# A change to a kernel

A Trainium2 kernel in raw Bass. Each change is traced through the code before it is run; then its result is given, and at the end why.

## The inputs

From the reference program:

~~~python
kernel_name = 'mk_metaformer_d1_conv_nchw384_r2_16ce35'
~~~

The reference program's inputs, by name, type and shape:

~~~text
x: float32 [16, 192, 32, 32]
L0_conv_temperature: float32 [8, 1, 1]
L0_conv_qkv_w: float32 [576, 192]
L0_conv_qkv_b: float32 [576]
L0_conv_proj_w: float32 [192, 192]
L0_conv_proj_b: float32 [192]
L0_ffn_gate_w: float32 [192, 4]
L0_ffn_gate_b: float32 [4]
L0_ffn_w1: float32 [4, 192, 768]
L0_ffn_b1: float32 [4, 768]
L0_ffn_w2: float32 [4, 768, 192]
L0_ffn_b2: float32 [4, 192]
~~~

## The kernel

This version passes the check below. Parts that the changes do not touch are left out, as marked.

~~~python
from contextlib import ExitStack
import concourse.bass as bass
from concourse import mybir
F32 = mybir.dt.float32
F16 = mybir.dt.float16
I32 = mybir.dt.int32
ALU = mybir.AluOpType
ACT = mybir.ActivationFunctionType
AX = mybir.AxisListType
B, C, NTOK = 16, 192, 1024
NH, HD = 8, 24
P = 128
HC = C // 2
NT = NTOK // P
HALF = 512
QKV = 3 * C
QCOLS = QKV // 2
NE, HID = 4, 4 * C
WJ = (QKV + C) // HC
PROJ = QKV + NE
WCOLS = PROJ + C + NE
WSCALE = 64.0
OSCALE = 16.0
NK = HID // P
PAIRS = [(a, b) for a in range(NE) for b in range(a + 1, NE)]
NPAIR = len(PAIRS)
# ... lines 27 to 35 left out
WPIECES = 5
WUNIT = 12
EXP_RANGE = 60.0
KROWS = 4 * HD
REP_Q, REP_K = 16 * 4, 16 * 6
SROWS = KROWS + 2
# ... lines 42 to 50 stand in the diff
LN1_EPS, LN2_EPS, NORM_EPS = 1e-6, 1e-5, 1e-12
MAGIC = 1597463007.0
PRODUCTS = [(0, 0, P), (1, 1, P), (2, 2, P), (0, 3, P), (1, 4, P)]
class Steps:
    def __init__(self, eng, sem, base=0):
        self.eng, self.sem, self.base, self.n = eng, sem, base, 0
# ... lines 57 to 62 left out
    def now(self, ins):
        self.wait(self.mark(ins))
# ... lines 65 to 73 left out
def mean_and_var(eng, steps, stats, mean, var, t, eps, done=None):
# ... lines 75 to 81 left out
    last = eng.tensor_tensor(var, var, t, ALU.add)
    if done is None:
        steps.now(last)
    else:
        last.then_inc(done, 1)
class Mlp:
    def __init__(self, nc, ctx):
        def sb(name, shape, dt=F32):
            return ctx.enter_context(nc.sbuf_tensor(name, shape, dt))
# ... lines 91 to 93 left out
        self.s_bl = ctx.enter_context(nc.semaphore("m_b_load"))
        self.s_load = ctx.enter_context(nc.semaphore("m_w_load"))
        self.s_split = ctx.enter_context(nc.semaphore("m_w_split"))
        self.s_pack = ctx.enter_context(nc.semaphore("m_w_pack"))
        self.rows = nc.dram_tensor("sorted_rows", [NPAIR * CAP, ROW], F32, kind="Internal").ap()
        self.pack = nc.dram_tensor("expert_pack", [NE, P, PACK], F32, kind="Internal").ap()
        self.y_tokens = nc.dram_tensor("y_tokens", [B * NTOK + TROWS, C], F32, kind="Internal").ap()
    def stage(self, nc, ctx):
        def sb(name, shape, dt=F32):
            return ctx.enter_context(nc.sbuf_tensor(name, shape, dt))
# ... lines 104 to 110 left out
        nqk, nsplit = 2 * QKRING * 2 * C, QRING * 4 * C
        self.qk = heads[:, 0:nqk].bitcast(F32).rearrange("p (t h d) -> p t h d", t=QKRING, h=2 * NH)
# ... lines 113 to 117 left out
        self.x_in = tokens[0:HC, 0:2 * NTOK].rearrange("p (k n) -> p k n", k=2)
        self.x_tok = tokens[:, 2 * NTOK:].rearrange("p (t c) -> p t c", t=NT)
        self.stage_g = sb("stage_g", [P, 3, NE])
        self.half_g = sb("half_g", [HC, 2, NE])
        self.half_b = sb("half_b", [HC, 2])
        self.bias_g = sb("bias_g", [P, NE])
    def load_small(self, dma, proj_b, gate_w, gate_b):
        for s, (lo, hi) in enumerate(((0, P), (P, C), (64, C))):
# ... lines 126 to 128 left out
        for k in range(2):
            dma(self.half_b[:, k:k + 1], proj_b[k * HC:(k + 1) * HC].rearrange("(r a) -> r a", a=1)).then_inc(self.s_bl, 16)
# ... lines 131 to 144 left out
    def load_expert(self, sp, e, w1, w2):
        for s, (lo, hi, at) in enumerate(((0, P, 0), (P, C, 0), (64, C, 0))):
            sp.dma_start(self.stage1[at:at + hi - lo, s, :], w1[e, lo:hi, :]).then_inc(self.s_load, 16)
        sp.dma_start(self.stage1[64:P, 1, :], w1[e, 0:64, :]).then_inc(self.s_load, 16)
        sp.dma_start(self.stage2[:, :, :], w2[e].rearrange("(k p) c -> p k c", p=P)).then_inc(self.s_load, 16)
    def split_piece(self, dve, e, i):
# ... lines 151 to 153 left out
        if i < 2:
            dst, src = ((w1[:, e, 0:3, :], a[:, :, :]), (w2[:, e, 0, :, :], b[:, :, :]))[i]
            dve.tensor_scalar(dst, src, WSCALE, None, ALU.mult).then_inc(self.s_split, 1)
# ... lines 157 to 164 left out
        dve.scalar_tensor_tensor(lo, src, WSCALE, hi, ALU.mult, ALU.subtract).then_inc(self.s_split, 1)
def post_order():
    out = []
    for r in range(NT + 2):
        out += [(k, r - lag) for lag, k in enumerate("abc") if 0 <= r - lag < NT]
# ... lines 170 to 177 left out
              "place": 46, "put": (47, 48, 49, 50, 51, 52, 53, 54)}
TABLE_AT, GX_AT = 48, 63
def unit_jobs(post_units):
    jobs = {u: [] for u in range(UNITS)}
    for t, u in enumerate(X_UNITS):
        jobs[u].append(("x", t))
    jobs[ROUNDS[0] - 1].append(("n", 0))
    for r, u in enumerate(ROUNDS):
        if r < NT:
            jobs[u].append(("u", r))
            jobs[u + 1].append(("v", r))
        if r >= 2:
            jobs[u + 1].append(("q", r - 2))
        if r + 1 < NT:
            jobs[u + 2].append(("n", r + 1))
    for job, u in zip(post_order(), post_units):
        jobs[u].append(job)
    jobs[EARLY_ROUTE["place"]].append(("r", 0))
    jobs[LATE_ROUTE["place"]].append(("r", 1))
    jobs[TABLE_AT].append(("z", 0))
    return jobs
# ... lines 199 to 205 left out
def has_post(img):
    return not isinstance(img, int) or img >= 1
def routes(img):
    out = []
    if not isinstance(img, int) or 2 <= img < B:
        out.append((EARLY_ROUTE, img - 1))
    if isinstance(img, int) and img >= B - 1:
        out.append((LATE_ROUTE, img))
    return out
def jobs_at(img, u):
    late = isinstance(img, int) and img >= B - 1
    early = not isinstance(img, int) or 2 <= img < B
    runs = {"a": has_post(img), "b": has_post(img), "c": has_post(img), "z": isinstance(img, int) and img == B}
    return [(k, t) for k, t in (LATE_JOBS if late else JOBS)[u]
            if ((early, late)[t] if k == "r" else runs.get(k, has_pre(img)))]
def jobs_of(img):
    return [j for u in range(UNITS) for j in jobs_at(img, u)]
def on_scalar(img, kind):
    if isinstance(img, int) and img == -1:
        return kind in "qn"
    if isinstance(img, int) and img == B:
        return kind == "b"
    return kind in "qn"
def count(img, jobs, scalar=None):
    return sum(scalar is None or on_scalar(img, k) == scalar for k, _ in jobs)
def jobs_before(img, scalar=None):
    if isinstance(img, int):
        return sum(count(i, jobs_of(i), scalar) for i in range(-1, img))
    return jobs_before(3, scalar) + count(3, jobs_of(3), scalar) * (img - 3)
def attention_phase(nc, ctx, mlp, mlp_args, x, temp, qkv_w, qkv_b, proj_w, proj_b, x1_tokens):
    def sb(name, shape, dt=F32):
        return ctx.enter_context(nc.sbuf_tensor(name, shape, dt))
    def sem(name):
        return ctx.enter_context(nc.semaphore(name))
    x_img = x.rearrange("b (k c) h w -> b c k (h w)", k=2)
    mlp.stage(nc, ctx)
    ident, ident16 = mlp.ident, mlp.ident16
    ones = sb("ones", [P, P])
# ... lines 244 to 246 left out
    bias_qkv = sb("bias_qkv", [P, QKV])
# ... lines 248 to 263 left out
    qk, qk_split = mlp.qk, mlp.qk_split
    heads_t = mlp.heads_t
    qk_sq = sb("qk_sq", [P, 2 * NH, HD])
# ... lines 267 to 269 left out
    v_aug = sb("v_aug", [P, 2, NT, NH, 32])
    stacks = [mlp.stacks_even, sb("stacks_odd", [SROWS, 2, NH, NTOK], F16)]
    o_sb = sb("o_sb", [P, 2, 2, NTOK])
# ... lines 273 to 279 left out
    bias_gx = sb("bias_gx", [HC, 2, NE])
    const_gx = sb("const_gx", [P, NE])
    gx = sb("gx", [P, NT, NE])
# ... lines 283 to 308 left out
    index = sb("index", [P, NT], I32)
# ... lines 310 to 318 left out
    last_row = sb("last_row", [P, NPAIR])
    flat = sb("probs", [P, PRING * NTOK])
    probs = flat[:, :].rearrange("p (r n) -> p r n", r=PRING)
    tile_d, tile_in, tile_v = (flat[:, i * NTOK:i * NTOK + NTILE * NPAIR].rearrange("p (i c) -> p i c", c=NPAIR) for i in range(3))
    tile_row, tile_a, tile_b = (flat[:, (3 + i) * NTOK:(3 + i) * NTOK + NTILE] for i in range(3))
    nsrc = WJ * 2 * C
# ... lines 325 to 332 stand in the diff
    s_filled = sem("s_filled")
    s_wg = sem("s_wg")
    s_wgc = sem("s_wgc")
    s_scatter = [sem("s_scatter_low"), sem("s_scatter_high")]
    s_carry = sem("s_carry")
    s_wload = sem("s_wload")
# ... lines 339 to 346 left out
    with nc.Block() as block:
        @block.sync
        def _(sp):
            wv = qkv_w.rearrange("(j r) c -> r j c", r=HC)
            wp = proj_w.rearrange("(j r) c -> r j c", r=HC)
# ... lines 352 to 356 left out
            sp.dma_start(bias_qkv[:, :], qkv_b.rearrange("(a n) -> a n", a=1).to_broadcast([P, QKV])).then_inc(s_bload, 16)
            sp.dma_start(bias_proj[:, :], proj_b.rearrange("(a n) -> a n", a=1).to_broadcast([P, C])).then_inc(s_bload, 16)
            sp.wait_ge(s_const, 6)
            for stack in stacks:
# ... lines 361 to 368 left out
        def _(act):
# ... lines 370 to 372 left out
            for stack in stacks:
# ... lines 374 to 378 left out
        def _(pool):
# ... lines 380 to 386 left out
            own.now(pool.memset(v_aug[:, :, :, :, HD:HD + 1], 1.0 / OSCALE))
            own.now(pool.memset(v_aug[:, :, :, :, HD + 1:32], 0.0))
            own.now(pool.memset(ones[:, :], 1.0))
# ... lines 390 to 403 left out
            for c, (a, b) in enumerate(PAIRS):
# ... lines 405 to 416 left out
        def _(pe):
# ... lines 418 to 420 left out
            for s, lo in ((0, 0), (1, P), (2, 64)):
                for j in range(0, WJ, 4):
                    if n >= 2:
                        pe.wait_ge(s_wt_free, n - 1)
                    for i in range(4):
                        mm = pe.transpose(ps_m[:, n % 2, i * HC:(i + 1) * HC], w_src[:, j + i, lo:lo + P], ident[0:HC, 0:HC])
                    mm.then_inc(s_wt, 1)
# ... lines 428 to 430 left out
            for k in range(2):
                mm = pe.matmul(ps_s[:, 0, 0, 0:NE], ones[0:HC, :], mlp.half_g[:, k, :], start=(k == 0), stop=(k == 1))
            mm.then_inc(s_wg, 1)
            pe.wait_ge(s_wgc, 1)
            for s, lo in ((0, 0), (1, P), (2, 64)):
                for k in range(2):
                    mm = pe.matmul(ps_s[:, (s + 1) // 2, (s + 1) % 2, 0:NE], w_src[:, WJ - 2 + k, lo:lo + P],
# ... lines 438 to 444 stand in the diff
            st = Steps(dve, s_setup)
            dve.wait_ge(s_temps, 16)
            st.mark(dve.memset(minus_half[:, :], -0.5))
            st.mark(dve.memset(temps16[:, 0:NH], 1.0))
            st.mark(dve.tensor_copy(temps16[:, NH:2 * NH], temps[:, :]))
            st.now(dve.tensor_scalar(shift[:, 0, :], temps[:, :], -1.0, None, ALU.mult))
            st.now(dve.tensor_tensor(shift[:, 1, :], shift[:, 0, :], temps[:, :], ALU.max))
            st.now(dve.tensor_scalar(shift[:, 0, :], shift[:, 1, :], -EXP_RANGE, 0.0, ALU.add, ALU.max))
            st.now(dve.tensor_scalar(shift[:, 1, :], shift[:, 0, :], -1.0, None, ALU.mult))
            st.now(dve.tensor_copy(shift_hi[:, :], shift[:, 1, :]))
            st.now(dve.tensor_tensor(shift[:, 1, :], shift[:, 1, :], shift_hi[:, :], ALU.subtract))
            st.now(dve.tensor_tensor(shift[:, 0, :], shift_hi[:, :], shift[:, 1, :], ALU.subtract))
# ... lines 457 to 460 left out
            for s in range(3):
                for j in range(0, WJ, 4):
                    dve.wait_ge(s_wt, n + 1)
                    lo, hi = j * HC, (j + 4) * HC
                    if hi <= QKV:
                        mm = dve.tensor_scalar(w_f32[:, s, lo:hi], ps_m[:, n % 2, 0:hi - lo], WSCALE, None, ALU.mult)
                    else:
                        dve.tensor_scalar(w_f32[:, s, lo:QKV], ps_m[:, n % 2, 0:QKV - lo], WSCALE, None, ALU.mult)
                        mm = dve.tensor_scalar(w_f32[:, s, PROJ:PROJ + C], ps_m[:, n % 2, QKV - lo:hi - lo], WSCALE, None,
                                               ALU.mult)
                    mm.then_inc(s_wt_free, 1)
                    n += 1
            dve.wait_ge(s_wg, 1)
            st.now(dve.tensor_scalar(mean_g[:, :], ps_s[:, 0, 0, 0:NE], 1.0 / C, None, ALU.mult))
            st.now(dve.tensor_tensor(mlp.stage_g[:, :, :], mlp.stage_g[:, :, :],
                                     mean_g[:, :].unsqueeze(1).to_broadcast([P, 3, NE]), ALU.subtract))
            st.now(dve.tensor_tensor(mlp.half_g[:, :, :], mlp.half_g[:, :, :],
                                     mean_g[0:HC, :].unsqueeze(1).to_broadcast([HC, 2, NE]), ALU.subtract))
            dve.tensor_tensor(bias_gx[:, :, :], mlp.half_g[:, :, :],
                              mlp.half_b[:, :].unsqueeze(2).to_broadcast([HC, 2, NE]), ALU.mult).then_inc(s_wgc, 1)
            st.now(dve.tensor_scalar(w_f32[:, :, QKV:PROJ], mlp.stage_g[:, :, :], WSCALE, None, ALU.mult))
            for s in range(3):
                dve.wait_ge(s_wg, 2 + s)
# ... lines 484 to 490 stand in the diff
            st.now(dve.tensor_tensor(w_all[0:64, 4, :], w_f32[0:64, 1, :], w_all[0:64, 1, :], ALU.subtract))
            st.now(dve.memset(w_all[64:P, 4, :], 0.0))
            dve.wait_ge(s_bload, 32)
    s_job = sem("s_job")
    s_job_done = sem("s_job_done")
# ... lines 496 to 498 left out
    s_rep_q, s_rep_k = ([sem(f"s_rep_{kind}{r}") for r in range(2)] for kind in "qk")
    s_scores = sem("s_scores")
    s_probs = sem("s_probs")
    s_pv = sem("s_pv")
    s_o = sem("s_o")
# ... lines 504 to 519 left out
    s_table = sem("s_table")
    def wait_taken(eng, img, job):
        n = job if isinstance(job, int) else jobs_of(img).index(job)
        if n < 0:
            img, n = img - 1, n + len(jobs_of(img - 1))
        scalar = on_scalar(img, jobs_of(img)[n][0])
# ... lines 526 to 535 stand in the diff
        for j in range(2):
            for at in (0, 2 * HD):
                sp.dma_start(stacks[nxt][at:at + 2 * HD, 0, j:NH:2, cols],
                             heads_t[2 * HD * j:2 * HD * (j + 1), r, 0:half, :]).then_inc(s_rep_q[r], 16)
        for j in range(2):
            for at, lo, n in ((0, 0, 2 * HD), (2 * HD, HD, HD), (3 * HD, 0, HD)):
                lo += 2 * HD * j
                sp.dma_start(stacks[nxt][at:at + n, 1, j:NH:2, cols],
                             heads_t[lo:lo + n, r, half:NH, :]).then_inc(s_rep_k[r], 16)
    def sp_image(sp, img, par):
        if not isinstance(img, int) or img + 2 < B:
            sp.wait_ge(s_job, jobs_before(img) + jobs_of(img).index(("x", NT - 1)) + 1)
            nxt = img + 2 if isinstance(img, int) else (img + 2) % B
            sp.dma_start(x_in[:, :, :], x_img[nxt]).then_inc(s_x, 16)
        if has_pre(img):
            for pair in range(NT // 2):
                wait_taken(sp, img, ("q", 2 * pair + 1))
                place_heads(sp, 1 - par, pair)
        if isinstance(img, int) and img == B - 1:
            sp.wait_ge(s_job, jobs_before(B - 1))
            sp.wait_ge(s_x, 16 * (B + 1))
            sp.wait_ge(s_xn, NT * B)
            sp.wait_ge(s_res, NT // 2 * B)
            for e in range(NE):
                if e:
                    sp.wait_ge(mlp.s_split, WPIECES * e)
                mlp.load_expert(sp, e, mlp_args[2], mlp_args[4])
                if e:
# ... lines 564 to 594 stand in the diff
            mm = pe.matmul(out, rows_t[0:rows, c, :], w_all[0:rows, w, cols], start=(i == 0), stop=(i == 4))
        return mm
    def pe_job(pe, img, par, n, job):
        kind, t = job
        bank = job_bank(img, par, n)
        if isinstance(img, int) and img == B and n == 2:
            pe.wait_ge(s_probs, UNITS * B)
# ... lines 602 to 609 stand in the diff
            if t == 0:
                pe.wait_ge(s_x, 16 * (img + 2))
            for k in range(2):
                mm = pe.transpose(bank[:, k * HC:(k + 1) * HC], x_in[:, k, tile], ident[0:HC, 0:HC])
        elif kind == "n":
            pe.wait_ge(s_xn, npre + t + 1)
            b16 = bank.bitcast(F16)
            for k in range(3):
                mm = pe.transpose(b16[:, k * P:(k + 1) * P], xn_split[:, t % 2, k * P:(k + 1) * P], ident16[:, :])
        elif kind in "uv":
            if kind == "u":
                wait_taken(pe, img, ("n", t))
            off = QCOLS * "uv".index(kind)
            end = off + QCOLS + NE * "uv".index(kind)
            mm = products(pe, bank[:, 0:end - off], xn_t[:, t % 2, :, :], slice(off, end))
        elif kind == "q":
            pe.wait_ge(s_qk, npre + t + 1)
            b16 = bank.bitcast(F16)
            for h in range(NH):
                mm = pe.transpose(b16[0:KROWS, h * P:(h + 1) * P],
                                  qk_split[:, t % QRING, 2 * h:2 * h + 2, :].rearrange("p h n -> p (h n)"), ident16[:, :])
        elif kind == "a":
            if t == 0:
                pe.wait_ge(s_o, 4 * img)
            for g in range(2):
                mm = pe.transpose(bank[:, g * P:(g + 1) * P], o_sb[:, 1 - par, g, tile], ident[:, :])
        elif kind == "b":
            pe.wait_ge(s_o_lo, NT * (img - 1) + t + 1)
            b16 = bank.bitcast(F16)
            for k in range(3):
                mm = pe.transpose(b16[:, k * P:(k + 1) * P], o_split[:, t % 2, k * P:(k + 1) * P], ident16[:, :])
        elif kind == "r":
            pe.wait_ge(s_count, routes(img)[-1 if t else 0][1])
            pe.matmul(bank[:, 0:NPAIR], before16[:, :], counts[:, 0:NPAIR], start=True, stop=False)
            mm = pe.matmul(bank[:, 0:NPAIR], ones16[:, :], counts[:, NPAIR:2 * NPAIR], start=False, stop=True)
        elif kind == "z":
            pe.wait_ge(s_carry, B + 1)
            mm = pe.matmul(bank[:, 0:NPAIR], ones16[:, :], counts[:, NPAIR:2 * NPAIR], start=True, stop=True)
        else:
            wait_taken(pe, img, ("b", t))
            mm = products(pe, bank[:, 0:C + NE], o_t[:, t % 2, :, :], slice(PROJ, WCOLS))
        mm.then_inc(s_job, 1)
    def pe_image(pe, img, par, attend=True):
        n = 0
# ... lines 654 to 663 stand in the diff
    def act_image(act, img, par, attend=True):
        n = 0
        for u in range(UNITS):
            if attend:
                act.wait_ge(s_scores, UNITS * img + u + 1)
                if not (isinstance(img, int) and UNITS * img + u < PRING):
                    act.wait_ge(s_pv, PVS * img + 2 * ((u - PRING) // GH) + 2)
                act.activation(probs[:, u % PRING, :], ps_s[:, u % 2, :, :].rearrange("p f n -> p (f n)"),
                               ACT.Exp).then_inc(s_probs, 1)
            for at, number in routes(img):
                if u == at["exp"]:
                    act.wait_ge(s_logit, number)
                    act.activation(expo[:, :, :], logits[:, :, :], ACT.Exp).then_inc(s_exp, 1)
            for kind, t in jobs_at(img, u):
                scalar, bank = on_scalar(img, kind), job_bank(img, par, n)
                if scalar:
                    act.wait_ge(s_job, jobs_before(img) + n + 1)
                if scalar and kind in "nb":
                    act.activation((xn_t if kind == "n" else o_t)[:, t % 2, :, :].rearrange("p k n -> p (k n)"),
                                   bank.bitcast(F16)[:, 0:3 * P], ACT.Copy).then_inc(s_job_act, 1)
                elif scalar:
                    pair = t // 2
                    if t % 2 == 0 and not (isinstance(img, int) and img == -1 and pair < 2):
                        for sem_r, step in ((s_rep_q[pair % 2], REP_Q), (s_rep_k[pair % 2], REP_K)):
                            act.wait_ge(sem_r, step * (2 * (img + 1) + pair // 2))
                    act.activation(heads_t[:, pair % 2, :, t % 2 * P:(t % 2 + 1) * P],
                                   bank.bitcast(F16)[0:KROWS, :].rearrange("p (h n) -> p h n", h=NH),
# ... lines 691 to 698 stand in the diff
        bank = job_bank(img, par, n)
        dve.wait_ge(s_job, jobs_before(img) + n + 1)
        if not (isinstance(img, int) and img == -1 and n == 0):
            dve.wait_ge(s_job_done, done)
        nxt = 1 - par
        if kind == "x":
            if t % 2 == 0 and not (isinstance(img, int) and img == -1):
                dve.wait_ge(s_res, NT // 2 * img + t // 2 + 1)
            dve.bn_stats(stats[:, t, :], bank[:, 0:C])
            dve.tensor_copy(x_tok[:, t, :], bank[:, 0:C]).then_inc(s_job_done, 1)
        elif kind == "u":
            if not (isinstance(img, int) and img == -1 and t < QKRING):
                dve.wait_ge(s_qk, NT * (img + 1) + t + 1 - QKRING)
            dve.scalar_tensor_tensor(qk[:, t % QKRING, :, :].rearrange("p h d -> p (h d)")[:, 0:QCOLS], bank[:, 0:QCOLS],
                                     1.0 / WSCALE, bias_qkv[:, 0:QCOLS], ALU.mult, ALU.add).then_inc(s_job_done, 1)
        elif kind == "v":
            dve.tensor_scalar(gx[:, t, :], bank[:, QCOLS:QCOLS + NE], 1.0 / WSCALE, None, ALU.mult)
            dve.scalar_tensor_tensor(v_aug[:, nxt, t, :, 0:HD], bank[:, HC:HC + C].rearrange("p (h d) -> p h d", d=HD),
                                     1.0 / WSCALE, bias_qkv[:, 2 * C:QKV].rearrange("p (h d) -> p h d", d=HD),
                                     ALU.mult, ALU.add)
            dve.scalar_tensor_tensor(qk[:, t % QKRING, :, :].rearrange("p h d -> p (h d)")[:, QCOLS:2 * C], bank[:, 0:HC],
                                     1.0 / WSCALE, bias_qkv[:, QCOLS:2 * C], ALU.mult, ALU.add).then_inc(s_job_done, 1)
        elif kind == "a":
            o = bank[:, 0:2 * P].rearrange("p (h d) -> p h d", d=32)
            post.now(dve.reciprocal(o_rec[:, :], o[:, :, HD]))
            if t >= 2:
                dve.wait_ge(s_o_lo, NT * (img - 1) + t - 1)
            elif not (isinstance(img, int) and img == 1):
                dve.wait_ge(s_o_lo, NT * (img - 1))
            rec = o_rec[:, :].unsqueeze(2).to_broadcast([P, NH, HD])
            hi = o_split[:, t % 2, 0:C]
            dve.tensor_tensor(o_norm[:, t % 2, :].rearrange("p (h d) -> p h d", d=HD), o[:, :, 0:HD], rec, ALU.mult)
            dve.tensor_tensor(hi.rearrange("p (h d) -> p h d", d=HD), o[:, :, 0:HD], rec,
                              ALU.mult).then_inc(s_job_done, 1)
        elif kind == "b":
            dve.tensor_copy(o_t[:, t % 2, :, :].rearrange("p k n -> p (k n)"),
                            bank.bitcast(F16)[:, 0:3 * P]).then_inc(s_job_done, 1)
        elif kind == "r":
            route.now(dve.tensor_tensor(place[:, :], bank[:, 0:NPAIR], pair_base[:, :], ALU.add))
# ... lines 738 to 743 left out
            dve.tensor_reduce(index_f[:, :], spot[:, :, :], AX.X, ALU.add).then_inc(s_job_done, 1)
            dve.wait_ge(s_job_done, done + 1)
            for half in s_scatter:
                dve.wait_ge(half, 8 * NT * routes(img)[-1 if t else 0][1])
            dve.tensor_copy(index[:, :], index_f[:, :]).then_inc(s_index, 1)
        elif kind == "z":
            tile_table(dve, bank, route)
        else:
# ... lines 752 to 755 left out
            scale = 1.0 / (WSCALE * OSCALE)
            dve.scalar_tensor_tensor(dots[:, t, :], bank[:, C:C + NE], scale, gx_res[:, nxt, t, :], ALU.mult, ALU.add)
            dve.scalar_tensor_tensor(rows_x1[:, t, :], bank[:, 0:C], scale, x_res[:, nxt, t, :],
                                     ALU.mult, ALU.add).then_inc(s_job_done, 1)
# ... lines 760 to 814 left out
    def tile_table(dve, bank, route):
        by_tile = lambda v: v.unsqueeze(1).to_broadcast([P, NTILE, NPAIR])
        number = iota_t[:, :].unsqueeze(2).to_broadcast([P, NTILE, NPAIR])
        dve.tensor_copy(held[:, :], bank[:, 0:NPAIR]).then_inc(s_job_done, 1)
        dve.wait_ge(s_job_done, jobs_before(B, False) + count(B, jobs_of(B), False))
# ... lines 820 to 824 left out
        route.now(dve.tensor_tensor_scan(tile_end[:, :], ones[:, 0:NPAIR], ntile[:, :], 0.0, ALU.mult, ALU.add))
# ... lines 826 to 834 left out
        for i, v in enumerate((tile_a, tile_b)):
# ... lines 836 to 838 left out
        for i, v in enumerate((tile_row, tile_a, tile_b)):
            dve.tensor_copy(mlp.table[:, i, :], v).then_inc(s_table, 1)
        dve.wait_ge(s_table, 3)
    def split_rows(dve, img, t, pre):
# ... lines 843 to 845 left out
            dve.wait_ge(s_xn, NT * (img + 1) + t)
        if t >= 2:
            wait_taken(dve, img, ("n", t - 2))
        pre.now(dve.tensor_scalar(xn[:, :], x_tok[:, t, :], mean[:, t:t + 1], rstd[:, t:t + 1],
                                  ALU.subtract, ALU.mult))
        pre.now(dve.tensor_copy(xn_split[:, t % 2, 0:C], xn[:, :]))
        dve.tensor_tensor(xn_split[:, t % 2, C:2 * C], xn[:, :], xn_split[:, t % 2, 0:C],
                          ALU.subtract).then_inc(s_xn, 1)
    def head_norms(dve, img, t, pre):
        wait_taken(dve, img, ("v", t))
        if not (isinstance(img, int) and img == -1 and t == 0):
            dve.wait_ge(s_sumsq, NT * (img + 1) + t)
        pre.now(dve.tensor_tensor(qk_sq[:, :, :], qk[:, t % QKRING, :, :], qk[:, t % QKRING, :, :], ALU.mult))
        dve.tensor_reduce(sumsq[:, t, :], qk_sq[:, :, :], AX.X, ALU.add).then_inc(s_sumsq, 1)
    def split_heads(dve, img, t, pre, part):
        high, low = (qk_split[:, t % QRING, :, i * HD:(i + 1) * HD] for i in range(2))
        if part == 0:
            dve.wait_ge(s_inv, NT * (img + 1) + t + 1)
            pre.now(dve.scalar_tensor_tensor(scale16[:, :], inv_norm[:, t, :], 1.0 / NORM_EPS, temps16[:, :],
                                             ALU.min, ALU.mult))
            pre.now(dve.tensor_tensor(qk[:, t % QKRING, :, :], scale16[:, :].unsqueeze(2).to_broadcast([P, 2 * NH, HD]),
                                      qk[:, t % QKRING, :, :], ALU.mult))
        elif part == 1:
            if t >= QRING:
                wait_taken(dve, img, ("q", t - QRING))
            pre.now(dve.tensor_copy(high, qk[:, t % QKRING, :, :]))
        else:
            dve.tensor_tensor(low, qk[:, t % QKRING, :, :], high, ALU.subtract).then_inc(s_qk, 1)
    def keep_input(pool, img, par, i):
        wait_taken(pool, img, ("c", 2 * i + 1) if has_post(img) else ("x", 2 * i + 1))
# ... lines 876 to 878 left out
    def pool_image(pool, img, par):
        for u in range(UNITS):
            for at, number in routes(img):
                if u == at["rstd"]:
                    pool.wait_ge(s_var2, number)
                    pool.tensor_tensor(rows_rstd, var2[:, :], minus_half[:, 0:NT], ALU.pow).then_inc(s_rstd2, 1)
                if u == at["put"][0]:
# ... lines 886 to 888 left out
                if u in at["put"]:
                    t = at["put"].index(u)
                    pool.indirect_dma_start(mlp.rows[:, :], bass.IndirectOffsetOnAxis(ap=index[:, t:t + 1], axis=0),
                                            rows[:, t, :], None).then_inc(s_scatter[2 * t // NT], 16)
            if has_pre(img) and has_post(img):
# ... lines 894 to 899 left out
            for kind, t in jobs_at(img, u):
                if kind == "a":
# ... lines 902 to 904 left out
            if has_pre(img) and u - 1 in ROUNDS[:NT]:
                t = ROUNDS.index(u - 1)
                pool.wait_ge(s_sumsq, NT * (img + 1) + t + 1)
                pool.tensor_tensor(inv_norm[:, t, :], sumsq[:, t, :], minus_half[:, :], ALU.pow).then_inc(s_inv, 1)
        if has_pre(img):
            for i in range(NT // 2 - 1 if has_post(img) else 0, NT // 2):
                keep_input(pool, img, par, i)
    def dve_image(dve, img, par, attend=True):
        n = 0
        pre = Steps(dve, s_pre, PRE_STEPS * (img + 1))
        post = Steps(dve, s_post, POST_STEPS * (img - 1))
        route = Steps(dve, s_route, ROUTE_STEPS * (routes(img)[0][1] - 1) if routes(img) else 0)
        if has_pre(img) and not (isinstance(img, int) and img == -1):
# ... lines 918 to 927 stand in the diff
                n += 1
            if isinstance(img, int) and img == B - 1 and WUNIT <= u and (u % WUNIT) < WPIECES and u // WUNIT <= NE:
                if u == WUNIT:
                    dve.wait_ge(s_probs, UNITS * (B - 1))
                    dve.wait_ge(s_sumsq, NT * B)
                    dve.wait_ge(s_qk, NT * B)
                    for r in range(2):
                        dve.wait_ge(s_rep_q[r], 2 * REP_Q * B)
                        dve.wait_ge(s_rep_k[r], 2 * REP_K * B)
                    dve.wait_ge(s_job, jobs_before(B - 1))
                mlp.split_piece(dve, u // WUNIT - 1, u % WUNIT)
            for at, number in routes(img):
                for stage, step in (("stats", row_stats), ("logits", row_logits), ("ranks", row_ranks), ("gates", row_gates),
                                    ("classes", row_classes), ("pairs", row_pairs)):
                    if u == at[stage]:
                        step(dve, number, route)
            if has_pre(img):
                if u == GX_AT:
                    wait_taken(dve, img, ("c" if has_post(img) else "v", NT - 1))
                    pre.now(dve.tensor_tensor(std[:, :], var[:, :], rstd[:, :], ALU.mult))
                    pre.now(dve.tensor_tensor(gx[:, :, :], gx[:, :, :], std[:, :].unsqueeze(2).to_broadcast([P, NT, NE]),
                                              ALU.mult))
                    pre.now(dve.tensor_tensor(gx_res[:, 1 - par, :, :], gx[:, :, :],
                                              const_gx[:, :].unsqueeze(1).to_broadcast([P, NT, NE]), ALU.add))
# ... lines 952 to 961 left out
                if v in (0, 2, 3) and 0 < r <= NT:
                    split_heads(dve, img, r - 1, pre, (0, 2, 3).index(v))
                if v == 3 and 0 <= r and r + 2 < NT:
                    split_rows(dve, img, r + 2, pre)
        if has_post(img):
# ... lines 967 to 971 left out
    with nc.Block() as block:
        @block.sync
        def _(sp):
# ... lines 975 to 985 left out
        def _(pe):
            pe_image(pe, -1, 1, attend=False)
# ... lines 988 to 994 left out
            pe_image(pe, B, 0, attend=False)
        @block.scalar
        def _(act):
            act_image(act, -1, 1, attend=False)
# ... lines 999 to 1005 left out
            act_image(act, B, 0, attend=False)
        @block.gpsimd
        def _(pool):
# ... lines 1009 to 1020 left out
        def _(dve):
            dve_image(dve, -1, 1, attend=False)
# ... lines 1023 to 1029 left out
            dve_image(dve, B, 0, attend=False)
STEPS = 2 * NK
LAG = 2
HBUF, HSPLIT = 3, 4
# ... lines 1034 to 1036 left out
OUT_BUFS, OUT_BANKS = 4, 8
def mlp_phase(nc, ctx, mlp, x1_tokens, out):
# ... lines 1039 to 1042 left out
def expert_stage(nc, ctx, mlp):
    def sb(name, shape, dt=F32):
        return ctx.enter_context(nc.sbuf_tensor(name, shape, dt))
    def sem(name):
        return ctx.enter_context(nc.semaphore(name))
# ... lines 1048 to 1059 left out
    ps_h = ctx.enter_context(nc.psum_tensor("ps_h", [P, HBUF, TROWS], F32))
    ps_y = ctx.enter_context(nc.psum_tensor("ps_y", [P, 2, 2, 512], F32))
    ps_j = ctx.enter_context(nc.psum_tensor("ps_j", [P, 512], F32))
# ... lines 1063 to 1065 left out
    s_job = sem("m_job")
    s_job_done = sem("m_job_done")
# ... lines 1068 to 1101 left out
    def first_product(pe, tile, par, n):
        slot, k = n // NK, n % NK
        if n == 0:
            pe.wait_ge(s_job_done, SLOT * (tile + 1))
# ... lines 1106 to 1109 left out
        for i, (c, w, rows_k) in enumerate(PRODUCTS):
            mm = pe.matmul(ps_h[:, n % HBUF, :], w1(par, slot, w, k), xn_t[0:rows_k, par, c, :],
                           start=(i == 0), stop=(i == 4))
        mm.then_inc(s_w1, 1)
    def second_product(pe, tile, par, n):
# ... lines 1115 to 1118 left out
        for t in range(SLOT):
            y = ps_y[:, slot, t // 2, (t % 2) * C:(t % 2 + 1) * C]
            tok = slice(t * P, (t + 1) * P)
            for i, (hp, wp) in enumerate(((0, 0), (0, 1), (1, 0))):
                mm = pe.matmul(y, h_split[:, n % HSPLIT, hp, tok], w2(par, slot, wp, k),
                               start=(k == 0 and i == 0 and t % 2 == 0), stop=(k == NK - 1 and i == 2),
                               skip_group_check=True)
        mm.then_inc(s_w2, 1)
    def transposes(pe, tile, t):
        if t == 0:
            pe.wait_ge(s_xn, tile + 2)
        if not (isinstance(tile, int) and tile == -1 and t == 0):
            pe.wait_ge(s_job_done, SLOT * (tile + 1) + t)
        b16 = ps_j[:, :].bitcast(F16)
        for k in range(3):
            mm = pe.transpose(b16[:, k * P:(k + 1) * P], xn_split[:, t, k * P:(k + 1) * P], ident16[:, :])
        mm.then_inc(s_job, 1)
    def pe_tile(pe, tile, par, main=True):
        for n in range(STEPS):
# ... lines 1138 to 1141 left out
            elif n < LAG and has_last(tile):
# ... lines 1143 to 1145 left out
    def act_tile(act, tile, par):
        for n in range(STEPS):
# ... lines 1148 to 1151 left out
            act.activation(h_split[:, n % HSPLIT, 0, :], ps_h[:, n % HBUF, :], ACT.Gelu, bias=bias1(par, slot, k),
                           scale=1.0 / WSCALE)
            if not (isinstance(tile, int) and STEPS * tile + n < HBUF):
                act.wait_ge(s_h, STEPS * tile + n - HBUF + 1)
            act.activation(h_f32[:, n % HBUF, :], ps_h[:, n % HBUF, :], ACT.Gelu, bias=bias1(par, slot, k),
                           scale=1.0 / WSCALE).then_inc(s_gelu, 1)
# ... lines 1158 to 1164 left out
    def pool_tile(pool, tile, par, main=True):
# ... lines 1166 to 1188 left out
    def start_acc(dve, tile, nxt, pre):
        for slot in range(2):
            dve.wait_ge(s_pack[nxt][slot], loaded(tile + 1))
        for slot in range(2):
            for t in range(SLOT):
                ins = dve.scalar_tensor_tensor(acc[:, nxt, t, :], bias2(nxt, slot), rows[:, nxt, t, GATE + slot:GATE + slot + 1],
                                               acc[:, nxt, t, :] if slot else rows[:, nxt, t, 0:C], ALU.mult, ALU.add)
# ... lines 1196 to 1201 left out
    def dve_tile(dve, tile, par, main=True):
        nxt = 1 - par
        pre = Steps(dve, s_pre, TILE_PRE_STEPS * (tile + 1))
        own = Steps(dve, s_own, 0)
        for n in range(STEPS):
            if n == ADD_AT[1] and has_last(tile):
                add_expert(dve, tile - 1, nxt, 1, own)
# ... lines 1209 to 1212 left out
            if n == XN_AT:
                dve.wait_ge(s_row[nxt], loaded(tile + 1))
                if not (isinstance(tile, int) and tile == -1):
                    dve.wait_ge(s_xn, tile + 1)
                for t in range(SLOT):
                    pre.mark(dve.tensor_scalar(xn[:, t, :], rows[:, nxt, t, 0:C], rows[:, nxt, t, MEAN:MEAN + 1],
                                               rows[:, nxt, t, RSTD:RSTD + 1], ALU.subtract, ALU.mult))
# ... lines 1220 to 1222 left out
            if n == SUB_AT:
                dve.tensor_tensor(xn_split[:, :, C:2 * C], xn[:, :, :], xn_split[:, :, 0:C],
                                  ALU.subtract).then_inc(s_xn, 1)
                pre.now(dve.tensor_scalar(gate_w[:, nxt, :, :], rows[:, nxt, :, GATE:GATE + 2], 1.0 / WSCALE, None, ALU.mult))
            if N_AT <= n < N_AT + SLOT:
                t = n - N_AT
                dve.wait_ge(s_job, SLOT * (tile + 1) + t + 1)
                dve.tensor_copy(xn_t[:, nxt, :, t * P:(t + 1) * P],
                                ps_j[:, :].bitcast(F16)[:, 0:3 * P].rearrange("p (k n) -> p k n", k=3)).then_inc(s_job_done, 1)
            if n == ACC_AT:
                start_acc(dve, tile, nxt, pre)
            if n == ACC_AT + 1:
                if not (isinstance(tile, int) and tile < 1):
                    dve.wait_ge(s_put, 16 * SLOT * (tile + 1))
                dve.tensor_copy(token[:, nxt, :], rows[:, nxt, :, ID]).then_inc(s_token, 1)
# ... lines 1238 to 1240 left out
    with nc.Block() as block:
        @block.sync
        def _(sp):
# ... lines 1244 to 1255 left out
        def _(pe):
# ... lines 1257 to 1265 left out
        def _(act):
# ... lines 1267 to 1273 left out
        def _(pool):
# ... lines 1275 to 1286 left out
        def _(dve):
# ... lines 1288 to 1295 left out
def output_stage(nc, ctx, mlp, out):
    def sb(name, shape, dt=F32):
        return ctx.enter_context(nc.sbuf_tensor(name, shape, dt))
    def sem(name):
        return ctx.enter_context(nc.semaphore(name))
# ... lines 1301 to 1303 left out
    y_out = sb("y_out", [HC, 2, 2, NTOK])
    ps_t = ctx.enter_context(nc.psum_tensor("ps_t", [P, OUT_BANKS, 512], F32))
# ... lines 1306 to 1312 left out
    def evict(eng, copy, b, q, done):
# ... lines 1314 to 1317 left out
        copy(y_out[:, b % 2, :, q * 2 * P:(q + 1) * 2 * P],
             ps_t[0:HC, n % OUT_BANKS, :].rearrange("p (k n) -> p k n", k=2)).then_inc(done, 1)
    with nc.Block() as block:
        @block.sync
        def _(sp):
# ... lines 1323 to 1334 left out
        def _(pe):
            for b in range(B):
                pe.wait_ge(s_in[b % OUT_BUFS], 16 * (b // OUT_BUFS + 1))
                for q in range(GROUPS):
# ... lines 1339 to 1341 left out
                    for s in range(2):
                        for k in range(2):
                            mm = pe.transpose(ps_t[0:HC, n % OUT_BANKS, k * 2 * P + s * P:k * 2 * P + (s + 1) * P],
                                              y_in[:, b % OUT_BUFS, 2 * q + s, k * HC:(k + 1) * HC], mlp.ident[:, :])
                    mm.then_inc(s_t, 1)
        @block.vector
        def _(dve):
# ... lines 1349 to 1352 left out
        def _(act):
# ... lines 1354 to 1359 left out
def metaformer_block(nc, x, temp, qkv_w, qkv_b, proj_w, proj_b, gate_w, gate_b, w1, b1, w2, b2, out, x1_tokens=None):
    if x1_tokens is None:
        x1_tokens = nc.dram_tensor("x1_tokens", [B * NTOK, C], F32, kind="Internal").ap()
    mlp_args = (gate_w, gate_b, w1, b1, w2, b2)
    with ExitStack() as both:
        mlp = Mlp(nc, both)
        with ExitStack() as ctx:
            attention_phase(nc, ctx, mlp, mlp_args, x, temp, qkv_w, qkv_b, proj_w, proj_b, x1_tokens)
        with ExitStack() as ctx:
            mlp_phase(nc, ctx, mlp, x1_tokens, out)
def kernel(**inputs):
# ... lines 1371 to 1375 left out
    for name in _INS:
        a = _np.ascontiguousarray(inputs[name])
        arrays[f"in_{name}_dram"] = a
        args.append(nc.dram_tensor(f"in_{name}_dram", a.shape, mybir.dt.from_np(a.dtype), kind="ExternalInput").ap())
    for i, (shape, dtype) in enumerate(_OUTS):
        dt = mybir.dt.from_np(_np.dtype(dtype))
        args.append(nc.dram_tensor(f"out_{i}_dram", shape, dt, kind="ExternalOutput").ap())
# ... lines 1383 to 1385 left out
~~~

## The check

Each version is built for the chip and then run in the instruction-level simulator with its race detector on. The run must end, and the outputs must be finite and agree with the reference within bounds. A version can fail by a data race, a semaphore race, a deadlock, NaN or inf, wrong values, a read of memory that it has not written, or a refusal by the build. The simulator fills memory that was never written with NaN and refuses most reads of bytes that still belong to an earlier tile.

## Change 1, to the kernel above

~~~diff
--- before.py
+++ after.py
@@ -42,9 +42,10 @@
 GH = NH // 2
 UNITS = NH * NT
 PVS = 2 * UNITS // GH
-PV_LAG = GH + 1
-PV_AT = range(1, UNITS, 2)
-TAKE_AT = (2, 4)
+PHASE = UNITS // 4
+PV_UNITS = [GH * p + at for p in range(UNITS // GH) for at in ((6, 7) if p % (PHASE // GH) == 0 else (5, 7))]
+TAKE_AT = 4
+BANKS = 3
 PRING = 8
 QRING = 2
 QKRING = 4
@@ -325,8 +326,8 @@
     w_src = flat[0:HC, 0:nsrc].rearrange("p (j c) -> p j c", j=WJ)
     w_f32 = flat[:, nsrc:nsrc + 3 * WCOLS].rearrange("p (s n) -> p s n", s=3)
     ps_s = ctx.enter_context(nc.psum_tensor("ps_s", [P, 2, 2, HALF], F32))
-    ps_o = ctx.enter_context(nc.psum_tensor("ps_o", [P, 2, HALF], F32))
-    ps_m = ctx.enter_context(nc.psum_tensor("ps_m", [P, 2, HALF], F32))
+    ps_o = ctx.enter_context(nc.psum_tensor("ps_o", [P, HALF], F32))
+    ps_m = ctx.enter_context(nc.psum_tensor("ps_m", [P, BANKS, HALF], F32))
     s_const = sem("s_const")
     s_zero = sem("s_zero")
     s_fill = sem("s_fill")
@@ -438,7 +439,7 @@
                                    mlp.half_g[:, k, :], start=(k == 0), stop=(k == 1))
                 mm.then_inc(s_wg, 1)
             for k in range(2):
-                mm = pe.matmul(ps_o[:, 0, 0:NE], ones[0:HC, :], bias_gx[:, k, :], start=(k == 0), stop=(k == 1))
+                mm = pe.matmul(ps_o[:, 0:NE], ones[0:HC, :], bias_gx[:, k, :], start=(k == 0), stop=(k == 1))
             mm.then_inc(s_wg, 1)
         @block.vector
         def _(dve):
@@ -484,7 +485,7 @@
                 st.now(dve.tensor_scalar(w_f32[:, s, PROJ + C:WCOLS], ps_s[:, (s + 1) // 2, (s + 1) % 2, 0:NE], WSCALE,
                                          None, ALU.mult))
             dve.wait_ge(s_wg, 5)
-            st.now(dve.tensor_copy(const_gx[:, :], ps_o[:, 0, 0:NE]))
+            st.now(dve.tensor_copy(const_gx[:, :], ps_o[:, 0:NE]))
             dve.wait_ge(s_wt_free, n)
             st.now(dve.tensor_copy(w_all[:, 0:3, :], w_f32))
             st.now(dve.tensor_tensor(w_all[:, 3, :], w_f32[:, 0, :], w_all[:, 0, :], ALU.subtract))
@@ -526,10 +527,17 @@
         eng.wait_ge(s_job_act if scalar else s_job_done,
                     jobs_before(img, scalar) + count(img, jobs_of(img)[:n + 1], scalar))
     def job_bank(img, par, n):
-        odd = (jobs_before(img) if isinstance(img, int) else jobs_before(3) + (1 - par) * len(jobs_of(3))) % 2
         if isinstance(img, int) and img == B and n % 6 >= 2:
             return ps_s[:, (n % 6 - 2) // 2, n % 2, :]
-        return ps_m[:, (odd + n) % 2, :]
+        return ps_m[:, bank_of(img, par, n), :]
+    def bank_of(img, par, n):
+        return n % 6 if isinstance(img, int) and img == B else (n + par) % BANKS
+    def wait_bank(pe, img, par, n):
+        if n >= BANKS:
+            wait_taken(pe, img, n - BANKS)
+        elif not (isinstance(img, int) and img == -1):
+            of_bank = [i for i in range(len(jobs_of(img - 1))) if bank_of(img - 1, 1 - par, i) == bank_of(img, par, n)]
+            wait_taken(pe, img - 1, of_bank[-1])
     def place_heads(sp, nxt, pair):
         r, cols = pair % 2, slice(2 * pair * P, 2 * (pair + 1) * P)
         half = NH // 2
@@ -564,31 +572,34 @@
                     mlp.store_expert(sp, e - 1)
             mlp.store_expert(sp, NE - 1)
     def scores(pe, img, par, u):
-        g, m, j = u // (UNITS // 2), u % (UNITS // 2) // GH, u % GH
+        g, f, pair, j = u // (2 * PHASE), u // PHASE % 2, u % PHASE // GH, u % GH
         h = g * GH + j
         if u == 0:
             pe.wait_ge(s_ones, 2 + 2 * 16)
             for r in range(2):
+                pe.wait_ge(s_rep_q[r], 2 * REP_Q * img + REP_Q)
+        if u == PHASE:
+            for r in range(2):
                 pe.wait_ge(s_rep_q[r], 2 * REP_Q * (img + 1))
-                pe.wait_ge(s_rep_k[r], 2 * REP_K * (img + 1) - REP_K * r)
-        if g == 0 and m == NT - 2 and j == 0:
-            pe.wait_ge(s_rep_k[1], 2 * REP_K * (img + 1))
+        if u < PHASE and j == 0:
+            pe.wait_ge(s_rep_k[pair % 2], 2 * REP_K * img + REP_K * (pair // 2 + 1))
         if not (isinstance(img, int) and UNITS * img + u < 2):
             pe.wait_ge(s_probs, UNITS * img + (u - 1))
-        for f in range(2):
-            mm = pe.matmul(ps_s[:, u % 2, f, :], stacks[par][:, 1, h, m * P:(m + 1) * P],
+        for i in range(2):
+            m = 2 * pair + i
+            mm = pe.matmul(ps_s[:, u % 2, i, :], stacks[par][:, 1, h, m * P:(m + 1) * P],
                            stacks[par][:, 0, h, f * HALF:(f + 1) * HALF], start=True, stop=True)
         mm.then_inc(s_scores, 1)
     def pv(pe, img, par, k):
-        p, f = k // 2, k % 2
-        g, m = p // NT, p % NT
-        if f == 0:
+        p, i = k // 2, k % 2
+        g, m = p // NT, p % (PHASE // GH) * 2 + i
+        if i == 0:
             pe.wait_ge(s_probs, UNITS * img + GH * p + GH)
-        if m == 0 and not (isinstance(img, int) and img == 0 and g == 0):
-            pe.wait_ge(s_o, 4 * img + 2 * g + f - 1)
+        if m == 0 and not (isinstance(img, int) and img == 0 and p == 0):
+            pe.wait_ge(s_o, 4 * img + p // (PHASE // GH))
         for j in range(GH):
-            mm = pe.matmul(ps_o[32 * j:32 * j + 32, f, :], v_aug[:, par, m, g * GH + j, :],
-                           probs[:, (GH * p + j) % PRING, f * HALF:(f + 1) * HALF], start=(m == 0), stop=(m == NT - 1))
+            mm = pe.matmul(ps_o[32 * j:32 * j + 32, :], v_aug[:, par, m, g * GH + j, :],
+                           probs[:, (GH * p + j) % PRING, i * HALF:(i + 1) * HALF], start=(m == 0), stop=(m == NT - 1))
         mm.then_inc(s_pv, 1)
     def products(pe, out, rows_t, cols):
         for i, (c, w, rows) in enumerate(PRODUCTS):
@@ -602,8 +613,8 @@
         elif isinstance(img, int) and img == B and n > 2:
             if n >= 6:
                 wait_taken(pe, img, n - 6)
-        elif not (isinstance(img, int) and img == -1 and n < 2):
-            wait_taken(pe, img, n - 2)
+        else:
+            wait_bank(pe, img, par, n)
         tile = slice(t * P, (t + 1) * P)
         npre = NT * (img + 1)
         if kind == "x":
@@ -654,10 +665,10 @@
         for u in range(UNITS):
             if attend:
                 scores(pe, img, par, u)
-            if u in PV_AT and u >= PV_LAG and attend:
-                pv(pe, img, par, (u - PV_LAG) // 2)
-            elif u in PV_AT and u < PV_LAG and has_post(img):
-                pv(pe, img - 1, 1 - par, PVS + (u - PV_LAG) // 2)
+            if u in PV_UNITS and attend:
+                pv(pe, img, par, PV_UNITS.index(u))
+            elif u + UNITS in PV_UNITS and has_post(img):
+                pv(pe, img - 1, 1 - par, PV_UNITS.index(u + UNITS))
             for job in jobs_at(img, u):
                 pe_job(pe, img, par, n, job)
                 n += 1
@@ -691,8 +702,8 @@
                                    ACT.Copy).then_inc(s_job_act, 1)
                 n += 1
     def take_o(dve, img, par, g, f):
-        dve.wait_ge(s_pv, PVS * img + PVS // 2 * (g + 1) - 1 + f)
-        dve.tensor_copy(o_sb[:, par, g, f * HALF:(f + 1) * HALF], ps_o[:, f, :]).then_inc(s_o, 1)
+        dve.wait_ge(s_pv, PVS * img + PVS // 4 * (2 * g + f + 1))
+        dve.tensor_copy(o_sb[:, par, g, f * HALF:(f + 1) * HALF], ps_o[:, :]).then_inc(s_o, 1)
     def dve_job(dve, img, par, n, job, pre, post, route):
         kind, t = job
         done = jobs_before(img, False) + count(img, jobs_of(img)[:n], False)
@@ -918,10 +929,11 @@
             dve.wait_ge(s_xn, NT * (img + 1))
             dve.wait_ge(s_qk, NT * (img + 1))
         for u in range(UNITS):
-            if u in TAKE_AT and has_post(img):
-                take_o(dve, img - 1, 1 - par, 1, TAKE_AT.index(u))
-            if u - UNITS // 2 in TAKE_AT and attend:
-                take_o(dve, img, par, 0, TAKE_AT.index(u - UNITS // 2))
+            if u == TAKE_AT and has_post(img):
+                take_o(dve, img - 1, 1 - par, 1, 1)
+            elif u % PHASE == TAKE_AT and u > TAKE_AT and attend:
+                phase = u // PHASE - 1
+                take_o(dve, img, par, phase // 2, phase % 2)
             for job in jobs_at(img, u):
                 if not on_scalar(img, job[0]):
                     dve_job(dve, img, par, n, job, pre, post, route)
~~~

### Trace

1. Hunks in order.
 - Constants: `PHASE = 16`, a `PV_UNITS` list, scalar `TAKE_AT = 4`, `BANKS = 3`; `PV_LAG` and `PV_AT` go.
 - PSUM: `ps_o` becomes `[P, HALF]` and `ps_m` becomes `[P, 3, HALF]`.
 - Setup: the `ps_o` matmul and its copy to `const_gx` drop an index.
 - `job_bank`, `bank_of`, `wait_bank`: `ps_m` banks and waits on `s_job_act`/`s_job_done`.
 - `scores`: order g, f, pair, j; waits on `s_rep_q`/`s_rep_k`; two key tiles go into `ps_s[:, u % 2, i, :]`.
 - `pv`: new m, `s_o` value, one `ps_o` bank, probs half i.
 - `pe_job`, `pe_image`, `take_o`, `dve_image`: calls, `s_pv` values and placement.

2. PSUM space. `ps_s` takes 4 banks, `ps_o` 1 and `ps_m` 3, which makes 8. The Trainium skill's PSUM page gives 8 banks of 2 KiB per partition. Each matmul output is at most 512 fp32, one bank. It fits exactly, and the later stages allocate after this `ExitStack` closes.

3. PV schedule. p=0 gives 6,7; p=1: 9,11; p=2: 13,15; p=3: 17,19; p=4: 22,23; p=12: 54,55; p=14: 61,63; p=15: 65,67. That is 32 entries, equal to `PVS`. Units 1 and 3 of the next image match `u + UNITS` and give k=30,31. With `attend=False` at img B, unit 6 fails the first branch, and 70 is not in the list, so nothing extra is issued. At img −1 `has_post` is false.

4. Does the score layout match what `pv` reads? u=0: g=0, f=0, pair=0, m=0,1. u=21: f=1, pair=1, j=1, m=2,3. u=63: g=1, f=1, pair=3, j=3, m=6,7. The exp writes a slot holding key tile 2·pair in half 0 and the next in half 1, for queries of half f. In `pv`, p=5 gives g=0 and m=2,3, with slots (20+j)%8 written by units 20..23. Half i meets `v_aug[..., m, ...]`. For p=15, g=1 and m=6,7. Phase 2g+f stores to `o_sb[:, par, g, f * HALF:...]`. The values agree.

5. Accumulation in the single `ps_o` bank. Four heads share the bank at partitions 32j. The PSUM page says `first_mm` clears per bank × 32-partition quadrant, so four open groups in four quadrants are independent. Each quadrant runs m=0 with start through m=7 with stop, eight products per phase. All 128 rows are written before the copy.

6. Can the next phase overwrite `ps_o` while VectorE copies it? The take of phase 0 at u=20 waits `PVS*img + 8`, posted by p=3 at u=19. The next start, p=4 at u=22, waits `s_o >= 4*img + 1`. Takes at 20, 36, 52 and next image's 4 make `s_o` 4img+1 to 4img+4. p=8 waits +2 and p=12 waits +3. p=0 of img+1 waits 4(img+1) at u=6, after the take at u=4. For img 0, p=0 there is no earlier user besides setup, which is in the previous block. Bank access is fenced both ways.

7. Probs ring. The exp of unit u waits `PVS*img + 2*((u-8)//4) + 2`. u=8 needs 2 (PV at 6,7). u=20 needs 8 (17,19). u=24 needs 10 (22,23). u=0 of the next image needs 32img−2, p=14 posted. u=4 needs 32img, p=15 posted at units 1,3. No slot is overwritten before its two PV steps.

8. Cycle check. `scores(25)` waits for 24 exps, units 0..23, and those need only p≤3. PE at u=22 waits on VectorE's unit 20, whose take needs PE only through 19. VectorE work ahead of it consumes jobs of units up to 19, and ScalarE there needs PV no later than its own unit. p=4 at u=22 waits `s_probs` 20, scores issued already. p=15 at u=65 waits for 64, all issued. No cycle appears.

9. Are the split stack waits enough? Columns `2*pair*P` onward: pairs 0,1 fill query half 0, on semaphores r=0,1. At u=0 PE waits `128*img + 64` on each; at u=16 it waits the full 128(img+1). For keys, u=0 waits r0 at +96, u=4 r1 at +96, u=8 r0 at +192, u=12 r1 at +192, covering m=2·pair and 2·pair+1. Later phases reuse those columns.

10. The DMA page warns that two DMAs in flight on one semaphore can fill each other's count. Could pair 2 help meet +64 before pair 0 landed? ScalarE's q job t=4 waits `step * (2 * (img + 1) + pair // 2)` on both r0 semaphores, full completion of pair 0. SP issues pair 2 only after `wait_taken(sp, img, ("q", 2 * pair + 1))`. Pair 0 of the following image waits for all earlier counts likewise. The partial values are unambiguous.

11. Stack overwrite. SP writes `stacks[1 - par]` after q1 of img is taken; that PE job follows all of img−1's scores. The tensor engine page states that matmuls complete in program order, so `s_job` covers the reads.

12. Job banks. Inside an image, n and n−3 share a bank and `wait_taken(pe, img, n - BANKS)` waits its reader. Across images, bank is (n+par)%3. With par 0 and n=0, bank 0; the prior image uses (i+1)%3, and `of_bank[-1]` selects its last user. Parities −1→1 and 16→0 alternate. For img B, n=0,1 use banks 0,1 through `wait_bank`; n=2 waits `s_probs` for `ps_s`; n≥6 waits n−6, the same bank. The symbolic image counts from 3 with the class of image 2, so its predecessor has the same job list if the loop starts at 3; the loop bounds are left out.

13. Does anything rest on the old two-job lag? u waits n, c waits b, q waits `s_qk`, b waits `s_o_lo`, r waits `s_count`. `xn_t` for n(t+2) is written after `s_job` covers v(t). `o_t` for b(t) follows c(t−2), since round t holds c(t−2) and round t+1 holds b(t). These close without the lag.

14. `v_aug` is now read up to m=7 by u=19, earlier than before. v7 is written in the previous image. `head_norms` waits v7 taken, then `split_heads` raises `s_qk`, and PE's q7 waits for it; q7 precedes the next image. In the other direction, PV at units 1,3 reads m=6,7 of the buffer that v6 and v7 rewrite. VectorE waits `s_job` for those later PE jobs, so the reads are complete. The m=0 reads end at p=12, u=54,55, before the next v0.

15. `o_sb`: img's takes write buffer par, whose "a" transposes ran in img−1; VectorE had waited `s_job` for them. "a" at t=0 waits `s_o >= 4*img`, exactly all four takes. Whether left-out lines still use `PV_LAG` or `PV_AT` cannot be checked.

16. Weighing: no fault was found. The riskiest new access is the start of a phase in the only `ps_o` bank against the VectorE copy, closed by `pe.wait_ge(s_o, 4 * img + p // (PHASE // GH))`. Next is the partial stack wait, closed by ScalarE's `act.wait_ge(sem_r, ...)`. The forecast is that it passes, with residual doubt in the left-out loop bounds.

Verdict before the run: it passes the check (chance of passing: 87 in 100).

### Result

The version passed the check. It also gave the right result on a Trainium2 chip.

## Why change 1 passed

A near version failed with a data race:

~~~text
PsumBankConflict: PSUM bank conflict (core 0): DVE READ(ps_m) and the earlier PE WRITE(ps_m) both use PSUM bank 6, partitions 0-31, and nothing orders them: the earlier instruction is PE instruction #38 and engine DVE is only synchronized with PE instructions through #36.
Prior Instruction I-705 :  PE Matmult out=[dt.float32@ps_m_set+352:[[1024, 128], [1, 96]]] in=[dt.float32@ident_set:[[128, 96], [1, 96]], dt.float32@tokens_set+1152:[[3584, 96], [1, 128]]] start_tensor_calc=True stop_tensor_calc=True is_transpose=True tile_size=(128, 128) tile_position=(0, 0)  update:S[s_job]++1
[cut]
~~~

From that version to this one (the hunks that bear on the fault; 11 others are left out):

~~~diff
--- before.py
+++ after.py
@@ -42,7 +43,8 @@
 UNITS = NH * NT
 PVS = 2 * UNITS // GH
-PV_LAG = GH + 1
-PV_AT = range(1, UNITS, 2)
-TAKE_AT = (2, 4)
+PHASE = UNITS // 4
+PV_UNITS = [GH * p + at for p in range(UNITS // GH) for at in ((6, 7) if p % (PHASE // GH) == 0 else (5, 7))]
+TAKE_AT = 4
+BANKS = 3
 PRING = 8
 QRING = 2
@@ -232,16 +234,4 @@
         return sum(count(i, jobs_of(i), scalar) for i in range(-1, img))
     return jobs_before(3, scalar) + count(3, jobs_of(3), scalar) * (img - 3)
-def job_slots(img):
-    last, out = [-4, -3, -2, -1], []
-    for n, (kind, _) in enumerate(jobs_of(img)):
-        if kind == "q":
-            b = min(range(2), key=lambda b: max(last[2 * b:2 * b + 2]))
-            slots = (2 * b, 2 * b + 1)
-        else:
-            slots = (min(range(4), key=lambda h: last[h]),)
-        for h in slots:
-            last[h] = n
-        out.append(slots)
-    return out
 def attention_phase(nc, ctx, mlp, mlp_args, x, temp, qkv_w, qkv_b, proj_w, proj_b, x1_tokens):
     def sb(name, shape, dt=F32):
@@ -337,6 +327,6 @@
     w_f32 = flat[:, nsrc:nsrc + 3 * WCOLS].rearrange("p (s n) -> p s n", s=3)
     ps_s = ctx.enter_context(nc.psum_tensor("ps_s", [P, 2, 2, HALF], F32))
-    ps_o = ctx.enter_context(nc.psum_tensor("ps_o", [P, 2, HALF], F32))
-    ps_m = ctx.enter_context(nc.psum_tensor("ps_m", [P, 2, HALF], F32))
+    ps_o = ctx.enter_context(nc.psum_tensor("ps_o", [P, HALF], F32))
+    ps_m = ctx.enter_context(nc.psum_tensor("ps_m", [P, BANKS, HALF], F32))
     s_const = sem("s_const")
     s_zero = sem("s_zero")
@@ -538,24 +528,15 @@
                     jobs_before(img, scalar) + count(img, jobs_of(img)[:n + 1], scalar))
     def job_bank(img, par, n):
-        if isinstance(img, int) and img == B:
-            return ps_m[:, n % 2, :] if n % 6 < 2 else ps_s[:, (n % 6 - 2) // 2, n % 2, :]
-        slots = job_slots(img)[n]
-        return ps_m[:, slots[0] // 2, slots[0] % 2 * HALF // 2:(slots[-1] % 2 + 1) * HALF // 2]
-    def wait_slots(pe, img, n):
-        if isinstance(img, int) and img == B:
-            slots, before = (n % 2 * 2, n % 2 * 2 + 1), []
-        else:
-            slots, before = job_slots(img)[n], job_slots(img)[:n]
-        users = set()
-        for h in slots:
-            here = [i for i, used in enumerate(before) if h in used]
-            if here:
-                users.add((0, here[-1]))
-            elif not (isinstance(img, int) and img == -1):
-                users.add((-1, max(i for i, used in enumerate(job_slots(img - 1)) if h in used)))
-        for scalar in (False, True):
-            of_one = [(d, i) for d, i in users if on_scalar(img + d, jobs_of(img + d)[i][0]) == scalar]
-            if of_one:
-                wait_taken(pe, img + max(of_one)[0], max(of_one)[1])
+        if isinstance(img, int) and img == B and n % 6 >= 2:
+            return ps_s[:, (n % 6 - 2) // 2, n % 2, :]
+        return ps_m[:, bank_of(img, par, n), :]
+    def bank_of(img, par, n):
+        return n % 6 if isinstance(img, int) and img == B else (n + par) % BANKS
+    def wait_bank(pe, img, par, n):
+        if n >= BANKS:
+            wait_taken(pe, img, n - BANKS)
+        elif not (isinstance(img, int) and img == -1):
+            of_bank = [i for i in range(len(jobs_of(img - 1))) if bank_of(img - 1, 1 - par, i) == bank_of(img, par, n)]
+            wait_taken(pe, img - 1, of_bank[-1])
     def place_heads(sp, nxt, pair):
         r, cols = pair % 2, slice(2 * pair * P, 2 * (pair + 1) * P)
@@ -631,5 +615,5 @@
                 wait_taken(pe, img, n - 6)
         else:
-            wait_slots(pe, img, n)
+            wait_bank(pe, img, par, n)
         tile = slice(t * P, (t + 1) * P)
         npre = NT * (img + 1)
~~~

The easiest place to break was `ps_m`, where PE fills a bank for one job while VectorE or ScalarE drains another. Here `job_bank` gives each job before image B a whole 2 KiB bank, `(n + par) % BANKS`. `wait_bank` calls `wait_taken(pe, img, n - BANKS)`, or waits for the prior image's last user of that bank. PE therefore never writes a bank still being read.

The near version kept two `ps_m` banks cut into four 256-column halves, and `wait_slots` waited only for the last users of the same half. There `ps_s` had 4 banks and `ps_o` 2, so bank 6 is the first of `ps_m`. The reported write starts at column 352 = 256 + 96: the second transpose (`k` = 1) of an "x" job in the upper half. VectorE was synchronized with PE only through #36, and the write is #38. Its read was likely the lower half, since the message does not give its columns.

The deciding rule is in the message and in the Trainium skill's PSUM page: two engines must be ordered per bank and 32-partition quadrant, disjoint columns included. Freeing one bank by running `ps_o` a query half at a time pays for the third `ps_m` bank: 4 + 1 + 3 = 8.

The trace in hindsight. The forecast was right. Step 12 decided it, by following whole-bank reuse inside an image, across images and into image B. Steps 2 and 6 support it: the eight-bank sum, and the single `ps_o` bank ordered both ways by `s_pv` and `s_o`. Step 12 leaned on left-out loop bounds, and step 14 on the left-out `ROUNDS` placement for the order of v6 and v7 after units 1 and 3. Step 15 left open whether hidden lines still used `PV_LAG` or `PV_AT`. The pass settles those for the simulator, and the right result on the chip is a separate observation.

To carry over. When a change re-divides PSUM among concurrent jobs, check that each wait covers the last reader of the whole bank in the same 32-partition quadrants, not only of the same columns.
